# Gated top-k attention followed by causal attention and a mixture of experts

A Trainium2 kernel in raw Bass, and a series of changes to it. Each change is traced through the code, then its result is given.

The first function scores tokens with a small gating network and runs attention over selected tokens in two halves, n = 0 and n = 1, moving matmul results from eight PSUM banks to SBUF on the Scalar and Vector engines. The second function lists one trip's steps in `order_of_trip`, and `run` sends each engine through the same list, filtered by `kinds`, for b from -1 to 9. A trip overlaps causal attention of batch b, the expert layer of batch m = b - 1, the final norm of an earlier batch and the projections of the next. Matmuls run on the Tensor engine, exponentials and tanh on the Scalar engine, reductions and gating on the Vector engine, masking and sums on GpSimd, and loads, stores and row placement on the sync queue. Ordering between engines is by counted semaphores such as `spare_read`, `hid_ready` and `exp_ready`, whose targets are computed from trip and step numbers.

## The inputs

The reference program's inputs, by name, type and shape:

~~~text
L0_attn_x: float32 [8, 512, 128]
L0_attn_w_qkv: float32 [3072, 128]
L0_attn_w_out: float32 [128, 1024]
L0_attn_b_out: float32 [128]
L0_attn_ln_g: float32 [64]
L0_attn_ln_b: float32 [64]
L0_attn_w1: float32 [16, 64]
L0_attn_b1: float32 [16]
L0_attn_w2: float32 [1, 16]
L0_attn_b2: float32 [1]
L0_ffn_g1: float32 [128]
L0_ffn_Wq: float32 [128, 128]
L0_ffn_Wdkv: float32 [128, 64]
L0_ffn_Wuk: float32 [64, 128]
L0_ffn_Wuv: float32 [64, 128]
L0_ffn_Wo: float32 [128, 128]
L0_ffn_g2: float32 [128]
L0_ffn_gate_w: float32 [128, 8]
L0_ffn_w1: float32 [8, 128, 256]
L0_ffn_w2: float32 [8, 256, 128]
~~~

## The kernel

This version passes the check below. Parts that the changes do not touch are left out, as marked.

~~~python
from contextlib import ExitStack
import numpy as np
import concourse.bass as bass
from concourse import mybir
ALU = mybir.AluOpType
ACT = mybir.ActivationFunctionType
AX = mybir.AxisListType.X
F32 = mybir.dt.float32
F32R = mybir.dt.float32r
BF16 = mybir.dt.bfloat16
NEG_MAX = float(np.finfo(np.float32).min)
ds = bass.ds
B, T, D = 8, 512, 128
P = 128
C = T // P
NC = B * C
H, DH = 16, 64
INNER = H * DH
NI = INNER // P
TOPK = 32
HB = P // TOPK
NH = B // HB
GH = 16
GR0 = 32
LN_EPS = 1e-5
RMS_EPS = 1e-6
MH, MD = 16, 8
LAT = 64
NG = MH // 4
R = 32
SHIFT = 3 * MD
NE, EH = 8, 256
BIG = -1e30
class Chain:
    def __init__(self, eng, sem):
        self.eng, self.sem, self.n, self.base = eng, sem, 0, 0
    def __call__(self, ins):
        self.n += 1
        ins.then_inc(self.sem, 1)
        self.eng.wait_ge(self.sem, self.base + self.n)
def head_at(k):
    return 2 * (k % (H // 2)) + k // (H // 2)
def gated_attention(nc, keep, x, xT, wqkvT, woutT, b_out, ln_g, ln_b, w1gT, b1g, w2gT, b2g):
    X, ident, mhalf, r1 = keep["X"], keep["ident"], keep["mhalf"], keep["r1"]
    ctx = ExitStack()
    with ctx:
        def sb(name, shape, dt=F32):
            return ctx.enter_context(nc.sbuf_tensor(name, shape, dt))
        def sem(name):
            return ctx.enter_context(nc.semaphore(name))
        XT = sb("XT", [P, B * T])
        WQKV = sb("WQKV", [P, 3 * INNER])
        WOUT = sb("WOUT", [P, NI, D])
# ... lines 54 to 86 left out
        GR = sb("GR", [P, NC, 2 * TOPK + 1])
        SR = sb("SR", [P, NH, T])
# ... lines 89 to 91 left out
        QK = sb("QK", [P, 2 * NI, B * TOPK])
        V = sb("V", [P, NH, INNER])
        S0 = sb("S0", [P, NH, H, TOPK])
        mx = sb("mx", [P, NH, 6, H])
        BD = sb("BD", [P, H, P])
        BDT = sb("BDT", [P, H, P])
        OT = sb("OT", [P, NI, P])
# ... lines 99 to 109 left out
        bank = [ctx.enter_context(nc.psum_tensor(f"a{i}", [P, 512], F32)) for i in range(8)]
# ... lines 111 to 132 left out
        def _(sp):
            sp.dma_start(WQKV[:, 0:INNER], wqkvT[:, 0:INNER]).then_inc(ld_wq, 16)
            sp.dma_start(gcol[0:DH, :], ln_g).then_inc(ld_gate, 16)
            sp.dma_start(gcol[DH:P, :], ln_g).then_inc(ld_gate, 16)
            sp.dma_start(bcol[0:DH, :], ln_b).then_inc(ld_gate, 16)
            sp.dma_start(bcol[DH:P, :], ln_b).then_inc(ld_gate, 16)
            sp.dma_start(b2col[:, :], b2g).then_inc(ld_gate, 16)
            sp.wait_ge(zeroed, 1)
            for k in range(2):
                sp.dma_start(w1raw[DH * k:DH * k + DH, GR0 * k:GR0 * k + GH], w1gT).then_inc(ld_zero, 16)
                sp.dma_start(b1col[GR0 * k:GR0 * k + GH, :], b1g).then_inc(ld_zero, 16)
                sp.dma_start(w2col[GR0 * k:GR0 * k + GH, :], w2gT).then_inc(ld_zero, 16)
            for j in range(4):
                sp.dma_start(XT[:, 2 * T * j:2 * T * (j + 1)], xT[:, 2 * T * j:2 * T * (j + 1)]).then_inc(ld_xT[j], 16)
            sp.dma_start(X[:, :, :], x).then_inc(ld_x, 16)
            sp.dma_start(WQKV[:, INNER:3 * INNER], wqkvT[:, INNER:3 * INNER]).then_inc(ld_w, 16)
            sp.dma_start(WOUT[:, :, :], woutT.rearrange("(c p) d -> p c d", p=P)).then_inc(ld_w, 16)
            sp.dma_start(bout[:, :], b_out).then_inc(ld_w, 16)
            for tile, src in keep["loads"]:
                sp.dma_start(tile, src).then_inc(ld_next, 16)
            sp.wait_ge(ld_next, 16 * len(keep["loads"]))
# ... lines 154 to 201 left out
            def mean_square_root(b):
                pool.wait_ge(ms_ready, b + 1)
                cs = slice(C * b, C * b + C)
                pool.tensor_tensor(r1[:, cs], ve[:, cs], mhalf[:, cs], ALU.pow).then_inc(r1_ready, 1)
# ... lines 206 to 213 left out
        def _(pe):
# ... lines 215 to 220 left out
            def features(j):
                pe.wait_ge(ld_xT[j], 16)
                if j >= 2:
                    pe.wait_ge(f_sb, 2 * (j - 1))
                for k in range(2):
                    b = 2 * j + k
                    last = mm(bank[j % 2][DH * k:DH * k + DH, :], Wc[:, :], XT[:, T * b:T * b + T],
                              start=True, stop=True)
                last.then_inc(f_ps, 1)
# ... lines 230 to 273 left out
            for n in range(NH):
                for k in range(2):
                    if n == 1:
                        pe.wait_ge(v_sb, k + 1)
                    mm(bank[6 + k][:, :], Xc[:, P * n:P * n + P],
                       WQKV[:, 2 * INNER + 512 * k:2 * INNER + 512 * k + 512], start=True, stop=True).then_inc(v_ps, 1)
            for i in range(NI):
                last = mm(bank[4][:, B * i:B * i + B], WQKV[:, 2 * INNER + P * i:2 * INNER + P * i + P], xm[:, :],
# ... lines 282 to 284 left out
            for i in range(NI):
                mm(bank[5][0:B, 0:D], vmT[:, i, :], WOUT[:, i, :], start=(i == 0), stop=False)
            mm(bank[5][0:B, 0:D], ones8[:, :], bout[:, :], start=False, stop=True).then_inc(base_ps, 1)
            pe.wait_ge(base_sb, 1)
            for b in range(B):
# ... lines 290 to 335 left out
        def _(act):
            A = nc.scalar.activation
            own = Chain(act, act_own)
            for j in range(B // 2):
                act.wait_ge(f_ps, j + 1)
                if j >= 2:
                    act.wait_ge(g_ps, j - 1)
                A(Fc[:, j % 2, :], bank[j % 2][:, :], ACT.Copy).then_inc(f_sb, 1)
                A(sq[:, j % 2, :], bank[j % 2][:, :], ACT.Square).then_inc(f_sb, 1)
            for j in range(B // 2):
                act.wait_ge(g_used, j + 1)
                A(var[:, j, :], var[:, j, :], ACT.Sqrt).then_inc(std_ready, 1)
            for j in range(B // 2):
                act.wait_ge(hpre, j + 1)
                A(hid[:, j, :], hid[:, j, :], ACT.Gelu, bias=cbias[:, :]).then_inc(gelu, 1)
            act.wait_ge(sc_sb, 1)
            A(gv[:, :], scores[:, :], ACT.Sigmoid).then_inc(sig, 1)
            act.wait_ge(xs_ps, 1)
            for i in range(NI // 2, NI):
                act.wait_ge(qk_ps, i + 1)
                A(QK[:, 2 * i:2 * i + 2, :], bank[i % 4][:, :].rearrange("p (k t) -> p k t", k=2),
                  ACT.Copy).then_inc(k_sb, 1)
            for n in range(NH):
                for k in range(2):
                    act.wait_ge(v_ps, 2 * n + k + 1)
                    A(V[:, n, 512 * k:512 * k + 512], bank[6 + k][:, :], ACT.Copy).then_inc(v_sb, 1)
            def exponentials(n):
                act.wait_ge(s_shift, 2 * n + 1)
                A(mx[:, n, 1, :], mx[:, n, 0, :], ACT.Exp, scale=-1.0).then_inc(em, 1)
                act.wait_ge(s_shift, 2 * n + 2)
                A(S0[:, n, :, :], S0[:, n, :, :], ACT.Exp).then_inc(s_exp, 1)
            exponentials(0)
            for n in range(NH):
                for q in range(4):
                    act.wait_ge(bdT_ps, 4 * n + q + 1)
                    if n and q == 0:
                        act.wait_ge(o_ps, 1)
                    A(BDT[:, 4 * q:4 * q + 4, :], bank[4 * n + q][:, :].rearrange("p (k t) -> p k t", k=4),
                      ACT.Copy).then_inc(bdT_sb, 1)
                if n == 0:
                    exponentials(1)
                act.wait_ge(o_ps, n + 1)
                if n:
                    act.wait_ge(dl_ps, 1)
                for i in range(2):
                    A(OT[:, 4 * i:4 * i + 4, :], bank[4 * n + i][:, :].rearrange("p (k t) -> p k t", k=4),
                      ACT.Copy).then_inc(o_sb, 1)
            for b in range(B):
                act.wait_ge(off_ready, b + 1)
                for c in range(C):
                    i = C * b + c
                    last = A(X[:, i, :], y[:, i, :], ACT.Identity, scale=rs[:, i:i + 1], bias=off[:, i:i + 1])
                last.then_inc(x_ready, 1)
        @block.vector
        def _(dve):
            V_ = nc.vector
# ... lines 392 to 407 left out
            for j in range(B // 2):
                dve.wait_ge(g_ps, j + 1)
                V_.tensor_scalar(var[:, j, :], bank[6 + j % 2][0:64, :], LN_EPS, None, ALU.add).then_inc(g_used, 1)
            for j in range(B // 2):
                dve.wait_ge(std_ready, j + 1)
                own(V_.reciprocal(var[:, j, :], var[:, j, :]))
                V_.tensor_tensor(hid[:, j, :], bank[2 + j][0:64, :], var[:, j, :], ALU.mult).then_inc(hpre, 1)
            dve.wait_ge(sc_ps, 1)
            ins = V_.tensor_scalar(scores[:, :], bank[0][0:B, :], b2col[:, :], None, ALU.add)
# ... lines 417 to 425 left out
            own(V_.tensor_tensor(pos[:, :], pos[:, :], mask[:, :], ALU.mult))
            V_.tensor_scalar(slot[:, :], pos[:, :], -1.0, None, ALU.add).then_inc(slot_ready, 1)
            dve.wait_ge(slotT_ps, 1)
            V_.tensor_copy(slotT[:, :, :], bank[1][:, 0:B * C].rearrange("p (c b) -> p b c", b=B))
# ... lines 430 to 451 left out
            for i in range(NI // 2):
                dve.wait_ge(qk_ps, i + 1)
                V_.tensor_scalar(QK[:, 2 * i:2 * i + 2, :], bank[i % 4][:, :].rearrange("p (k t) -> p k t", k=2),
                                 DH ** -0.5, None, ALU.mult).then_inc(q_sb, 1)
            dve.wait_ge(vm_ps, 1)
            V_.tensor_copy(vmT[:, :, :], bank[4][:, 0:NI * B].rearrange("p (i b) -> p i b", b=B)).then_inc(vm_sb, 1)
# ... lines 458 to 464 left out
            for n in range(NH):
# ... lines 466 to 473 left out
                own(V_.tensor_reduce(m, S0[:, n, :, :], AX, ALU.max))
                V_.tensor_scalar(m, m, 0.0, None, ALU.max).then_inc(s_shift, 1)
                dve.wait_ge(s_shift, 2 * n + 1)
                V_.tensor_tensor(S0[:, n, :, :], S0[:, n, :, :], m.unsqueeze(2).broadcast_to([P, H, TOPK]),
                                 ALU.subtract).then_inc(s_shift, 1)
                dve.wait_ge(em, n + 1)
                dve.wait_ge(s_exp, n + 1)
# ... lines 481 to 495 left out
            def offset(b):
                dve.wait_ge(rstd_ready, b + 1)
                cs = slice(C * b, C * b + C)
                V_.scalar_tensor_tensor(out=off[:, cs], in0=mv[:, cs, 0], scalar=-1.0, in1=rs[:, cs],
                                        op0=ALU.mult, op1=ALU.mult).then_inc(off_ready, 1)
                own(V_.tensor_tensor(sqr[:, cs], rs[:, cs], rs[:, cs], ALU.mult))
                own(V_.tensor_tensor(sqr[:, cs], sqr[:, cs], mv[:, cs, 1], ALU.mult))
                V_.tensor_scalar(ve[:, cs], sqr[:, cs], RMS_EPS, None, ALU.add).then_inc(ms_ready, 1)
            for b in range(B):
                dve.wait_ge(at_ps, b + 1)
# ... lines 506 to 521 left out
SCORE_STEPS, WEIGHT_STEPS = 12, 12
SCORES = ([(c, h, 2) for c in (0, 1) for h in (0, 2)] + [(c, h, 1) for c in (2, 3) for h in range(4)])
WEIGHTS = ([(c, h, 1) for c in (0, 1) for h in range(4)] + [(c, h, 2) for c in (2, 3) for h in (0, 2)])
WEIGHED = [4, 8, 10, 12]
ADD_LAG = 4
UNIT_SLOTS = [18, 19, 20, 22, 23, 25, 26, 27, 29, 30, 31, 33, 34, 35, 37, 38, 39, 41, 42, 44, 45, 46]
SPARE = ("turn", "attnT", "project", "tokensT", "logits", "shiftT", "keys", "queries", "nextT", "qkv")
def order_of_trip():
    steps = []
    at = {
        0: [("here", "shift", 1)],
        1: [("here", "keys", 3)],
        2: [("here", "queries", 3), ("here", "place", 3)],
        3: [("here", "shiftT", 1), ("end", "add", NE - 1)],
        4: [("rest", "turn", 0), ("end", "norm", 0)],
        5: [("rest", "turn", 1)],
        6: [("ahead", "next", 0), ("rest", "turn", 2)],
        7: [("rest", "turn", 3), ("end", "norm root", 0)],
        8: [("ahead", "nextT", 0)],
        9: [("rest", "attnT", 0), ("end", "result", 0)],
        10: [("ahead", "qkv", 0), ("ahead", "parts", 0)],
        11: [("rest", "project", 0), ("rest", "statistics", 0)],
        12: [("rest", "moments", 0), ("ahead", "qkv", 1), ("here", "shift", 2),
             ("ahead", "parts", 1)],
        13: [("rest", "root", 0), ("ahead", "qkv", 2), ("ahead", "parts", 2)],
        14: [("rest", "scale", 0), ("rest", "residuals", 0)],
        15: [("here", "shiftT", 2)],
        16: [("rest", "tokensT", 0), ("rest", "split", 0)],
        17: [("ahead", "qkv", 3), ("ahead", "parts", 3)],
        18: [("rest", "logits", 0), ("rest", "rank", 0), ("ahead", "values", 0)],
        19: [("ahead", "keys", 4), ("rest", "compare", 0)],
        20: [("ahead", "queries", 4), ("ahead", "place", 4), ("rest", "count", 0)],
        21: [("rest", "combine", 0)],
        24: [("here", "shift", 3)],
        25: [("ahead", "keys", 5)],
        26: [("ahead", "queries", 5), ("ahead", "place", 5)],
        27: [("here", "shiftT", 3)],
        30: [("ahead", "values", 1)],
        36: [("ahead", "shift", 4)],
        37: [("ahead", "keys", 6)],
        38: [("ahead", "queries", 6), ("ahead", "place", 6)],
        39: [("ahead", "shiftT", 4)],
        42: [("ahead", "values", 2)],
    }
    units = [("hidden", 0)]
    for e in range(NE):
        units += [("hidden", k) for k in (2 * e + 1, 2 * e + 2) if k < 2 * NE - 1]
        units += [("hidden", 2 * NE - 1)] * (e == NE - 2) + [("down", e)]
    lagging = []
    def unit():
        if units:
            what = units.pop(0)
            steps.append(("rest",) + what)
            lagging.append([what, 0])
        for item in list(lagging):
            item[1] += 1
            if item[1] == 2:
                steps.append(("rest", {"hidden": "gate", "down": "sum"}[item[0][0]], item[0][1]))
                if item[0][0] == "hidden":
                    lagging.remove(item)
            elif item[1] == ADD_LAG:
                if item[0][1] < NE - 1:
                    steps.append(("rest", "add", item[0][1]))
                lagging.remove(item)
    for slot in range(NG * WEIGHT_STEPS):
# ... lines 587 to 596 left out
        for c in range(C):
            if (k - 1) % WEIGHT_STEPS == WEIGHED[c] % WEIGHT_STEPS and slot > 1:
                done = C * g + c - (C if k == 1 else 0)
                steps.append(("here", "value", done))
                if done % C == C - 1:
                    steps.append(("here", "heads", done // C))
        steps += at.get(slot, [])
        for _ in range(UNIT_SLOTS.count(slot)):
            unit()
    steps.append(("ahead", "maximum", 6 * SCORE_STEPS - 1))
    unit()
    steps += [("here", "value", NG * C - 1), ("here", "heads", NG - 1), ("ahead", "values", 3)]
    while units or lagging:
        unit()
    return steps
def causal_attention_and_experts(nc, keep, g2, gate_w, w1, w2, out):
# ... lines 613 to 616 left out
    with ctx:
        def sb(name, shape, dt=F32):
            return ctx.enter_context(nc.sbuf_tensor(name, shape, dt))
        def sem(name):
            return ctx.enter_context(nc.semaphore(name))
# ... lines 622 to 652 left out
        hid = sb("hid2", [P, 2, 2, T])
        tanh = sb("tanh", [P, 2, T])
        vstage = sb("vstage", [P, C, D])
        tTh, tTl = sb("tTh", [P, T], F32R), sb("tTl", [P, T], F32R)
        acc = sb("acc", [P, C, D])
        outb = sb("outb", [P, C, D])
        w1raw = prob[:, 0, :, :].rearrange("p a t -> p (a t)").rearrange("p (e h) -> p e h", e=NE)
        psS = ctx.enter_context(nc.psum_tensor("psS", [P, 2, 512], F32))
        psW = ctx.enter_context(nc.psum_tensor("psW", [P, 2, 512], F32))
        psV = ctx.enter_context(nc.psum_tensor("psV", [P, 512], F32))
        psHid = ctx.enter_context(nc.psum_tensor("psHid", [P, 512], F32))
        psY = ctx.enter_context(nc.psum_tensor("psY", [P, 512], F32))
        spare = ctx.enter_context(nc.psum_tensor("spare", [P, 512], F32))
        names = """ld_e const w_ps w_ready xr_ready spare_full spare_read v_placed qpad_in s_ps max_ready
            shift_ready shift_in st_ps exp_ready masked pv_done oT_sb high_ready prod_ready prod_used both_ready ms2_ready r2_ready t_ready
            tT_split lg_shift lg_exp comb_ready hid_ps tanh_ready hid_ready y_ps y_used ve3_ready rs3_ready
            out_ready out_done own_pool own_dve steps_dve steps_pool""".split()
        s = {n: sem(n) for n in names}
        full = order_of_trip()
        kinds = [[step[1:] for step in full if step[0] in parts] for parts in
                 (("ahead",), ("here", "ahead"), ("here", "rest", "ahead"), ("here", "rest", "end", "ahead"),
                  ("here", "rest", "end"), ("rest", "end"), ("end",))]
        uses = [sum(step[0] in SPARE for step in steps) for steps in kinds]
        def run(eng, trip, chain=None, meanwhile=None):
            used = 0
            for b in range(-1, 2):
                if b == 0 and meanwhile:
                    meanwhile()
                trip(kinds[b + 1], b, used)
                used += uses[b + 1]
            if chain:
                before, chain.n = chain.base + chain.n, 0
            with eng.Fori(2, B - 1) as b:
                if chain:
                    chain.base = before + (b - 2) * OWN_PER_TRIP
                trip(kinds[3], b, used + (b - 2) * uses[3])
            used += (B - 3) * uses[3]
            if chain:
                assert chain.n == OWN_PER_TRIP, chain.n
                chain.base, chain.n = before + (B - 3) * OWN_PER_TRIP, 0
            for b in range(B - 1, B + 2):
                trip(kinds[b - B + 5], b, used)
                used += uses[b - B + 5]
        def counter(steps, used):
            place = {step: used + i + 1 for i, step in enumerate(t for t in steps if t[0] in SPARE)}
            return lambda what, n=0: place[what, n]
        def projection_bank(steps, n):
            return spare if ("weight", 0) in steps else (spare, psV, psHid, psY)[n]
        def hidden_bank(steps, n):
            return (psHid[:, :], 1) if ("weight", 0) in steps else ((psHid[:, :], psW[:, 0, :])[n % 2], 2)
        def wait(eng, name, count):
            if not isinstance(count, int) or count > 0:
                eng.wait_ge(s[name], count)
        out_v = out.rearrange("b (c p) d -> p (b c) d", p=P)
        block = ctx.enter_context(nc.Block())
        @block.sync
        def _(sp):
            sp.dma_start(g2c[:, :], g2).then_inc(s["ld_e"], 16)
            sp.dma_start(wgate[:, :], gate_w).then_inc(s["ld_e"], 16)
            sp.dma_start(w1raw, w1.rearrange("e d h -> d e h")).then_inc(s["ld_e"], 16)
            sp.dma_start(wexp2[:, :, :, :], w2.rearrange("e (k p) d -> p e k d", p=P)).then_inc(s["ld_e"], 16)
            def trip(steps, b, used):
                use = counter(steps, used)
                for what, n in steps:
                    if what == "place":
                        sp.wait_ge(s["spare_read"], use("queries", n))
                        wait(sp, "st_ps", WEIGHT_STEPS * (NG * b + n - 3))
                        for a in range(4):
                            rows = slice(R * a, R * a + R)
                            sp.dma_start(qpad[rows, 4 * (n % NG) + a, :].bitcast(F32),
                                         qT[rows, n % NG, :].bitcast(F32)).then_inc(s["qpad_in"], 16)
                    elif what == "shiftT":
                        sp.wait_ge(s["spare_read"], use("shiftT", n))
                        wait(sp, "s_ps", SCORE_STEPS * (NG * b + n + 1))
                        for a in range(4):
                            row = R * a + SHIFT
                            sp.dma_start(qpad[row:row + 2, 4 * (n % NG) + a, :].bitcast(F32),
                                         shiftT[2 * a:2 * a + 2, n % 2, :].bitcast(F32)).then_inc(s["shift_in"], 16)
                    elif what == "result":
                        sp.wait_ge(s["out_ready"], b - 1)
                        sp.dma_start(out_v[:, ds(C * (b - 2), C), :], outb[:, :, :]).then_inc(s["out_done"], 16)
            run(sp, trip)
            sp.wait_ge(s["out_done"], 16 * B + 16)
        @block.gpsimd
        def _(pool):
            own = Chain(pool, s["own_pool"])
            own(pool.memset(va[:, :, :, :], 0.0))
            own(pool.memset(va[:, :, :, MD:MD + 1], 1.0))
            def trip(steps, b, used):
                use = counter(steps, used)
                m = b - 1
                for what, n in steps:
                    if what == "values":
                        pool.wait_ge(s["spare_read"], use("qkv", C - 1))
                        wait(pool, "pv_done", NG * C * b + C * n + C)
                        if not isinstance(b, int):
                            pool.sem_inc(s["steps_pool"], 1)
                        for c in range(C):
                            last = pool.tensor_copy(va[:, c, 4 * n:4 * n + 4, 0:MD],
                                                    vstage[:, c, 4 * MD * n:4 * MD * n + 4 * MD].rearrange(
                                                        "p (h m) -> p h m", m=MD))
                        last.then_inc(s["v_placed"], 1)
                    elif what == "root":
                        pool.wait_ge(s["ms2_ready"], m + 1)
                        pool.tensor_tensor(r2[:, :], ms2[:, :], mhalf[:, 0:C], ALU.pow).then_inc(s["r2_ready"], 1)
                    elif what == "residuals":
                        pool.wait_ge(s["spare_read"], use("project"))
                        wait(pool, "out_ready", m)
                        pool.tensor_tensor(acc[:, :, :], X[:, ds(C * m, C), :], x2[:, :, :],
                                           ALU.add).then_inc(s["both_ready"], 1)
                    elif what == "value":
                        g, kc = divmod(n, C)
                        pool.wait_ge(s["exp_ready"], WEIGHT_STEPS * (NG * b + g) + WEIGHED[kc])
                        if not isinstance(b, int):
                            pool.sem_inc(s["steps_pool"], 1)
                        blk = prob[:, n % 2, :, P * kc:P * kc + P]
                        pool.affine_select(out=blk, in_=blk, compare_op=ALU.is_ge, fill=0.0, base=0,
                                           pattern=[[0, 4], [1, P]], channel_multiplier=-1).then_inc(s["masked"], 1)
                    elif what == "add":
                        of = m if n < NE - 1 else m - 1
                        if n == 0:
                            pool.wait_ge(s["both_ready"], of + 1)
                        else:
                            pool.wait_ge(s["prod_used"], NE * of + n)
                        pool.wait_ge(s["y_used"], NE * of + n + 1)
                        pool.tensor_tensor(acc[:, :, :], acc[:, :, :], prod[:, n % 2, :, :],
                                           ALU.add).then_inc(s["prod_used"], 1)
                    elif what == "norm root":
                        pool.wait_ge(s["ve3_ready"], m)
                        pool.tensor_tensor(rs3[:, :], ve3[:, :], mhalf[:, 0:C], ALU.pow).then_inc(s["rs3_ready"], 1)
            run(pool, trip)
        @block.tensor
        def _(pe):
            mm, tr = nc.tensor.matmul, nc.tensor.transpose
            mm(psS[:, 0, 0:2 * D], wd[:, :], wu[:, :, :], start=True, stop=True).then_inc(s["w_ps"], 1)
            pe.wait_ge(s["w_ready"], 1)
            def trip(steps, b, used):
                use = counter(steps, used)
                m = b - 1
                for what, n in steps:
                    if what == "qkv" and ("weight", 0) not in steps:
                        wait(pe, "spare_read", use("nextT"))
                    elif what in SPARE:
                        wait(pe, "spare_read", use(what, n) - 1)
                    if what == "nextT":
                        pe.wait_ge(s["xr_ready"], b + 2)
# ... lines 799 to 801 left out
                    elif what == "qkv":
                        mm(projection_bank(steps, n)[:, 0:3 * D], xrT[:, P * n:P * n + P], wqkv[:, :], start=True,
                           stop=True).then_inc(s["spare_full"], 1)
                    elif what in ("keys", "queries"):
                        stack = ks if what == "keys" else qs
# ... lines 807 to 826 left out
                    elif what == "tokensT":
                        pe.wait_ge(s["t_ready"], m + 1)
                        for c in range(C):
                            last = tr(spare[:, P * c:P * c + P], t[:, c, :], ident[:, :])
                        last.then_inc(s["spare_full"], 1)
                    elif what == "logits":
                        for c in range(C):
                            last = mm(spare[:, NE * c:NE * c + NE], tT[:, P * c:P * c + P], wgate[:, :], start=True,
                                      stop=True)
                        last.then_inc(s["spare_full"], 1)
                    elif what == "hidden":
                        e, k = divmod(n, 2)
                        dst, back = hidden_bank(steps, n)
                        if n == 0:
                            pe.wait_ge(s["tT_split"], m + 1)
                        else:
                            wait(pe, "hid_ready", 2 * NE * m + n + 1 - back)
                        for i, (w, v) in enumerate(((w1h, tTh), (w1h, tTl), (w1l, tTh))):
                            last = mm(dst, w[:, e, P * k:P * k + P], v[:, :], start=(i == 0), stop=(i == 2))
                        last.then_inc(s["hid_ps"], 1)
                    elif what == "down":
                        pe.wait_ge(s["hid_ready"], 2 * NE * m + 2 * n + 2)
                        if n:
                            pe.wait_ge(s["y_used"], NE * m + n)
# ... lines 851 to 855 left out
                    elif what == "score":
# ... lines 857 to 859 left out
                        if i == 0:
                            pe.wait_ge(s["qpad_in"], 64 * (NG * b + u + 1))
                        wait(pe, "max_ready", NG * SCORE_STEPS * b + n - 1)
                        for j in range(heads):
                            dst = psS[:, n % 2, 256 * j:512]
# ... lines 865 to 875 left out
                    elif what == "weight":
                        g, i = divmod(n, WEIGHT_STEPS)
                        kc, first, heads = WEIGHTS[i]
                        if i == 0:
                            pe.wait_ge(s["shift_in"], 64 * (NG * b + g + 1))
                        wait(pe, "exp_ready", NG * WEIGHT_STEPS * b + n - 1)
                        q0 = min(P * kc, 256)
                        for j in range(heads):
# ... lines 884 to 886 left out
                    elif what == "value":
                        g, kc = divmod(n, C)
                        pe.wait_ge(s["masked"], NG * C * b + n + 1)
                        if kc == 0:
                            pe.wait_ge(s["v_placed"], NG * b + g + 1)
                            wait(pe, "oT_sb", NG * b + g)
                        for a in range(4):
                            last = mm(psV[R * a:R * a + R, P * kc:T], va[:, kc, 4 * g + a, :],
# ... lines 895 to 899 left out
        def _(act):
            A = nc.scalar.activation
            def trip(steps, b, used):
                use = counter(steps, used)
                m = b - 1
                for what, n in steps:
                    if what in ("nextT", "attnT", "tokensT", "keys", "queries", "shiftT"):
                        act.wait_ge(s["spare_full"], use(what, n))
                    if what == "nextT":
                        A(xrT[:, :], spare[:, :], ACT.Copy).then_inc(s["spare_read"], 1)
                    elif what == "parts":
                        act.wait_ge(s["spare_full"], use("qkv", n))
                        if isinstance(b, int) and b < 0 and n == 0:
                            act.wait_ge(s["const"], 1)
                        src = projection_bank(steps, n)
                        q, k = (src[:, D * i:D * i + D].rearrange("p (h m) -> p h m", m=MD).unsqueeze(
                            2).broadcast_to([P, MH, 2, MD]) for i in range(2))
                        A(qs[:, n, :, 0:2 * MD].rearrange("p h (j m) -> p h j m", j=2), q, ACT.Copy)
                        A(ks[:, n, :, :].rearrange("p h (j m) -> p h j m", j=2)[:, :, :, 0:MD], k, ACT.Copy)
                        if n == 0:
                            wait(act, "v_placed", NG * (b + 1))
                        A(vstage[:, n, :], src[:, 2 * D:3 * D], ACT.Copy).then_inc(s["high_ready"], 1)
                    elif what == "attnT":
                        A(attnT[:, :], spare[:, :], ACT.Copy).then_inc(s["spare_read"], 1)
                    elif what == "keys":
                        wait(act, "st_ps", WEIGHT_STEPS * (NG * b + n - 3))
                        A(kT[:, n % NG, :], spare[:, :], ACT.Copy).then_inc(s["spare_read"], 1)
                    elif what == "queries":
                        wait(act, "qpad_in", 64 * (NG * b + n - 3))
                        A(qT[:, n % NG, :], spare[:, :], ACT.Copy).then_inc(s["spare_read"], 1)
                    elif what == "shiftT":
                        wait(act, "shift_in", 64 * (NG * b + n - 1))
                        A(shiftT[:, n % 2, :], spare[0:8, :], ACT.Copy).then_inc(s["spare_read"], 1)
                    elif what == "tokensT":
                        A(tTh[:, :], spare[:, :], ACT.Copy)
                        A(tT[:, :], spare[:, :], ACT.Copy).then_inc(s["spare_read"], 1)
                    elif what == "combine":
                        act.wait_ge(s["lg_shift"], m + 1)
                        A(ex[:, :, :], lgx[:, :, :], ACT.Exp).then_inc(s["lg_exp"], 1)
                    elif what == "hidden":
                        act.wait_ge(s["hid_ps"], 2 * NE * m + n + 1)
                        A(tanh[:, n % 2, :], hidden_bank(steps, n)[0], ACT.Tanh, scale=0.5).then_inc(s["tanh_ready"], 1)
                    elif what == "heads":
                        act.wait_ge(s["pv_done"], NG * C * b + C * n + C)
                        if n == 0 and ("turn", 0) in steps:
                            act.wait_ge(s["spare_full"], use("turn", C - 1))
                        A(oT[:, n, :], psV[:, :], ACT.Copy).then_inc(s["oT_sb"], 1)
                    elif what == "weight":
                        g, i = divmod(n, WEIGHT_STEPS)
                        kc, first, heads = WEIGHTS[i]
                        if n == 0 and isinstance(b, int) and b == 0:
                            act.wait_ge(s["w_ready"], 2)
                        if first == 0:
                            wait(act, "pv_done", NG * C * b + C * g + kc - 1)
                        act.wait_ge(s["st_ps"], NG * WEIGHT_STEPS * b + n + 1)
                        skip = P * kc - min(P * kc, 256)
                        width = T - P * kc
                        src = psW[:, n % 2, :].rearrange("p (j t) -> p j t", j=heads)[:, :, skip:skip + width]
                        A(prob[:, kc % 2, first:first + heads, P * kc:T], src, ACT.Exp).then_inc(s["exp_ready"], 1)
            run(act, trip)
        @block.vector
        def _(dve):
            V = nc.vector
            own = Chain(dve, s["own_dve"])
            def trip(steps, b, used):
                use = counter(steps, used)
                m = b - 1
                for what, n in steps:
# ... lines 968 to 972 left out
                    elif what == "parts":
                        dve.wait_ge(s["high_ready"], C * (b + 1) + n + 1)
                        src = projection_bank(steps, n)
                        q, k = (src[:, D * i:D * i + D].rearrange("p (h m) -> p h m", m=MD) for i in range(2))
                        V.tensor_tensor(qs[:, n, :, 2 * MD:3 * MD], q, qs[:, n, :, 0:MD].bitcast(F32), ALU.subtract)
                        V.tensor_tensor(ks[:, n, :, MD:2 * MD], k, ks[:, n, :, 0:MD].bitcast(F32),
                                        ALU.subtract).then_inc(s["spare_read"], 1)
                    elif what == "maximum":
                        u, i = divmod(n, SCORE_STEPS)
                        c, first, heads = SCORES[i]
                        dve.wait_ge(s["s_ps"], NG * SCORE_STEPS * b + n + 1)
                        src = psS[:, n % 2, :].rearrange("p (j t) -> p j t", j=heads)[:, :, 0:P * (c + 1)]
                        V.tensor_reduce(negmax[:, u % 2, c, first:first + heads], src, AX, ALU.max,
                                        negate=True).then_inc(s["max_ready"], 1)
                    elif what == "shift":
                        dve.wait_ge(s["max_ready"], SCORE_STEPS * (NG * b + n + 1))
                        own(V.tensor_copy(shift[:, :, :, 0], negmax[:, n % 2, :, :]))
                        V.tensor_tensor(shift[:, :, :, 1], negmax[:, n % 2, :, :], shift[:, :, :, 0].bitcast(F32),
                                        ALU.subtract).then_inc(s["shift_ready"], 1)
                    elif what == "turn":
                        dve.wait_ge(s["spare_full"], use("turn", n))
                        src = spare[:, :].rearrange("p (h r) -> p h r", r=R)
                        own(V.reciprocal(rden[:, n, :], src[:, :, MD]))
                        V.tensor_tensor(attn[:, n, :].rearrange("p (h m) -> p h m", m=MD), src[:, :, 0:MD],
                                        rden[:, n, :].unsqueeze(2).broadcast_to([P, MH, MD]),
                                        ALU.mult).then_inc(s["spare_read"], 1)
                    elif what == "statistics":
                        dve.wait_ge(s["spare_full"], use("project"))
# ... lines 1001 to 1020 left out
                    elif what == "split":
                        dve.wait_ge(s["spare_read"], use("tokensT"))
                        V.tensor_tensor(tTl[:, :], tT[:, :], tTh[:, :].bitcast(F32),
                                        ALU.subtract).then_inc(s["tT_split"], 1)
                    elif what == "rank":
                        dve.wait_ge(s["spare_full"], use("logits"))
# ... lines 1027 to 1030 left out
                        V.tensor_tensor(lgx[:, :, :], lg[:, :, :], top1[:, :].unsqueeze(2).broadcast_to([P, C, NE]),
                                        ALU.subtract).then_inc(s["lg_shift"], 1)
                    elif what == "compare":
                        other = lg[:, :, :].unsqueeze(2).broadcast_to([P, C, NE, NE])
# ... lines 1035 to 1042 left out
                    elif what == "combine":
# ... lines 1044 to 1048 left out
                        V.tensor_tensor(comb[:, :, :], rank[:, :, :],
                                        wrec[:, :].unsqueeze(2).broadcast_to([P, C, NE]),
                                        ALU.mult).then_inc(s["comb_ready"], 1)
                    elif what == "gate":
                        e, k = divmod(n, 2)
# ... lines 1054 to 1056 left out
                        V.scalar_tensor_tensor(out=hid[:, e % 2, k, :], in0=tanh[:, n % 2, :], scalar=1.0,
                                               in1=hidden_bank(steps, n)[0], op0=ALU.add, op1=ALU.mult).then_inc(s["hid_ready"], 1)
                    elif what == "sum":
                        if n == 0:
                            dve.wait_ge(s["comb_ready"], m + 1)
                        wait(dve, "prod_used", NE * m + n - 1)
                        dve.wait_ge(s["y_ps"], NE * m + n + 1)
                        V.tensor_tensor(prod[:, n % 2, :, :], psY[:, :].rearrange("p (c d) -> p c d", d=D),
                                        comb[:, :, n:n + 1].broadcast_to([P, C, D]), ALU.mult).then_inc(s["y_used"], 1)
                    elif what == "norm":
                        dve.wait_ge(s["prod_used"], NE * m)
# ... lines 1068 to 1073 left out
                        own(last)
                        V.tensor_scalar(ve3[:, :], mv3[:, :, 1], LN_EPS, None, ALU.add).then_inc(s["ve3_ready"], 1)
                    elif what == "result":
                        dve.wait_ge(s["rs3_ready"], m)
                        dve.wait_ge(s["out_done"], 16 * m)
                        for c in range(C):
                            last = V.tensor_scalar(outb[:, c, :], acc[:, c, :], mv3[:, c, 0:1], rs3[:, c:c + 1],
# ... lines 1081 to 1084 left out
            dve.wait_ge(s["w_ps"], 1)
            V.tensor_scalar(wqkv[:, D:3 * D], psS[:, 0, 0:2 * D], g1c[:, :], None, ALU.mult)
            V.tensor_scalar(wqkv[:, 0:D], wqkv[:, 0:D], g1c[:, :], MD ** -0.5, ALU.mult,
                            ALU.mult).then_inc(s["w_ready"], 1)
            V.memset(qs[:, :, :, :].bitcast(F32), 0.0).then_inc(s["const"], 1)
            dve.wait_ge(s["const"], 1)
            def expert_weights():
                dve.wait_ge(s["ld_e"], 64)
                V.tensor_scalar(w1raw, w1raw, g2c[:, :], None, ALU.mult)
                V.tensor_scalar(wexp2[:, :, :, :], wexp2[:, :, :, :], 0.5, None, ALU.mult)
                V.memset(outb[:, 0, 0:1], 0.0).then_inc(s["out_done"], 16)
                own(V.tensor_scalar(wgate[:, :], wgate[:, :], g2c[:, :], None, ALU.mult))
                own(V.tensor_copy(w1h[:, :, :], w1raw))
                V.tensor_tensor(w1l[:, :, :], w1raw, w1h[:, :, :].bitcast(F32), ALU.subtract).then_inc(s["w_ready"], 1)
            run(dve, trip, own, expert_weights)
OWN_PER_TRIP = 21
PER_TRIP = 0
INPUTS = ["x", "xT", "wqkvT", "woutT", "b_out", "ln_g", "ln_b", "w1gT", "b1g", "w2gT", "b2g"]
INPUTS2 = ["g2", "gate_w", "w1", "w2"]
def program(nc, ins, out):
    with ExitStack() as ctx:
        def sb(name, shape, dt=F32):
            return ctx.enter_context(nc.sbuf_tensor(name, shape, dt))
# ... lines 1108 to 1124 left out
def kernel(**inputs):
# ... lines 1126 to 1154 left out
    for name, v in laid.items():
        arrays[f"in_{name}"] = v = np.ascontiguousarray(v)
        ins[name] = nc.dram_tensor(f"in_{name}", v.shape, mybir.dt.from_np(v.dtype), kind="ExternalInput").ap()
    out = nc.dram_tensor("out", tokens.shape, F32, kind="ExternalOutput").ap()
# ... lines 1159 to 1162 left out
~~~

## The check

Each version is built for the chip and then run in the instruction-level simulator with its race detector on. The run must end, and the outputs must be finite and agree with the reference within bounds. A version can fail by a data race (a PSUM bank conflict among them), a semaphore race, a deadlock, NaN or inf, wrong values, a read of memory that it has not written, or a refusal by the build. The simulator fills memory that was never written with NaN and refuses most reads of bytes that still belong to an earlier tile.

## Change 1, to the kernel above

~~~diff
--- before.py
+++ after.py
@@ -370,15 +370,13 @@
                     act.wait_ge(bdT_ps, 4 * n + q + 1)
                     if n and q == 0:
                         act.wait_ge(o_ps, 1)
-                    A(BDT[:, 4 * q:4 * q + 4, :], bank[4 * n + q][:, :].rearrange("p (k t) -> p k t", k=4),
+                    A(BDT[:, 4 * q:4 * q + 4, :], bank[q][:, :].rearrange("p (k t) -> p k t", k=4),
                       ACT.Copy).then_inc(bdT_sb, 1)
-                if n == 0:
-                    exponentials(1)
                 act.wait_ge(o_ps, n + 1)
                 if n:
                     act.wait_ge(dl_ps, 1)
                 for i in range(2):
-                    A(OT[:, 4 * i:4 * i + 4, :], bank[4 * n + i][:, :].rearrange("p (k t) -> p k t", k=4),
+                    A(OT[:, 4 * i:4 * i + 4, :], bank[4 + i][:, :].rearrange("p (k t) -> p k t", k=4),
                       ACT.Copy).then_inc(o_sb, 1)
             for b in range(B):
                 act.wait_ge(off_ready, b + 1)
~~~

The BDT copies on the Scalar engine now read `bank[q]` and the OT copies `bank[4 + i]` for both values of `n`, and the call `exponentials(1)` is removed. Two things are to be checked: whether the banks read are those the Tensor engine fills for each `n`, and whether `em` and `s_exp` reach every count the Vector engine waits for.

The removed OT line read `bank[4 * n + i]`. With the Tensor engine's code untouched, `o_ps` at 1 announces products in `bank[0]` and `bank[1]`, while banks 4 to 7 serve n = 1. The new line reads `bank[4 + i]` already at n = 0, after waits for `s_shift` at 2, `bdT_ps` at 4 and `o_ps` at 1. The Vector engine's n = 1 turn must bring scores into `S0[:, 1]` out of n = 1's PSUM banks: the Scalar block has no such copy, and the Trainium skill's PSUM page bars GpSimd and DMA. The Scalar wait behind that read was `s_shift` at 3, inside `exponentials(1)`, and it is gone. The same page counts two engines reading one bank and quadrant as a collision, so the OT copy from `bank[4]` races.

With one call left, `em` and `s_exp` stop at 1, while `dve.wait_ge(em, n + 1)` asks for 2 at n = 1. That hang is a second fault. It is met later, because the Vector engine's bank read precedes this wait.

Verdict: it fails with a data race.

Result: the version failed with a data race.

~~~text
PsumBankConflict: PSUM bank conflict (core 0): Activation READ(a4) and the earlier DVE READ(a4) both use PSUM bank 4, partitions 0-31, and nothing orders them: the earlier instruction is DVE instruction #84 and engine Activation is only synchronized with DVE instructions through #83. Two engines may not access one 2048-byte PSUM bank within the same 32-partition quadrant at the same time, reads included and whether or not their bytes overlap (here partitions 0-31 on DVE and 0-127 on Activation): the bank is one single-ported RAM per partition and the hardware does not arbitrate. On trn2 the NEFF runs to completion and NRT reports TRAINIUM_NC_ERROR_TYPE_PSUM_COLLISION (NRT_EXEC_COMPLETED_WITH_ERR, code 1004), a colliding read can return corrupted data and a colliding Activation or DVE write is mostly dropped; measured for every pairing of a PE write, an Activation read or write and a DVE read or write in one block, clean across quadrants and across banks. Order the two with a semaphore wait, or put them on different banks. (neuron-cc's scheduler fences such pairs, in a pass concourse does not run; Tile serializes the accesses to each PSUM bank.)
[cut]
~~~

## Change 2, to the kernel above

~~~diff
--- before.py
+++ after.py
@@ -526,7 +526,7 @@
 ADD_LAG = 4
 UNIT_SLOTS = [18, 19, 20, 22, 23, 25, 26, 27, 29, 30, 31, 33, 34, 35, 37, 38, 39, 41, 42, 44, 45, 46]
 SPARE = ("turn", "attnT", "project", "tokensT", "logits", "shiftT", "keys", "queries", "nextT", "qkv")
-def order_of_trip():
+def order_of_trip(alone=False):
     steps = []
     at = {
         0: [("here", "shift", 1)],
@@ -538,7 +538,7 @@
         6: [("ahead", "next", 0), ("rest", "turn", 2)],
         7: [("rest", "turn", 3), ("end", "norm root", 0)],
         8: [("ahead", "nextT", 0)],
-        9: [("rest", "attnT", 0), ("end", "result", 0)],
+        9: [("first", "prepare", 0), ("rest", "attnT", 0), ("end", "result", 0)],
         10: [("ahead", "qkv", 0), ("ahead", "parts", 0)],
         11: [("rest", "project", 0), ("rest", "statistics", 0)],
         12: [("rest", "moments", 0), ("ahead", "qkv", 1), ("here", "shift", 2),
@@ -546,7 +546,7 @@
         13: [("rest", "root", 0), ("ahead", "qkv", 2), ("ahead", "parts", 2)],
         14: [("rest", "scale", 0), ("rest", "residuals", 0)],
         15: [("here", "shiftT", 2)],
-        16: [("rest", "tokensT", 0), ("rest", "split", 0)],
+        16: [("first", "prepare", 1), ("rest", "tokensT", 0), ("rest", "split", 0)],
         17: [("ahead", "qkv", 3), ("ahead", "parts", 3)],
         18: [("rest", "logits", 0), ("rest", "rank", 0), ("ahead", "values", 0)],
         19: [("ahead", "keys", 4), ("rest", "compare", 0)],
@@ -554,19 +554,19 @@
         21: [("rest", "combine", 0)],
         24: [("here", "shift", 3)],
         25: [("ahead", "keys", 5)],
-        26: [("ahead", "queries", 5), ("ahead", "place", 5)],
+        26: [("first", "prepare", 2), ("ahead", "queries", 5), ("ahead", "place", 5)],
         27: [("here", "shiftT", 3)],
         30: [("ahead", "values", 1)],
         36: [("ahead", "shift", 4)],
         37: [("ahead", "keys", 6)],
         38: [("ahead", "queries", 6), ("ahead", "place", 6)],
-        39: [("ahead", "shiftT", 4)],
+        39: [("first", "prepare", 3), ("ahead", "shiftT", 4)],
         42: [("ahead", "values", 2)],
     }
-    units = [("hidden", 0)]
+    units = []
     for e in range(NE):
-        units += [("hidden", k) for k in (2 * e + 1, 2 * e + 2) if k < 2 * NE - 1]
-        units += [("hidden", 2 * NE - 1)] * (e == NE - 2) + [("down", e)]
+        upto = min(2 * NE, 2 * e + (4 if alone or e == NE - 2 else 3))
+        units += [("hidden", k) for k in range(sum(u[0] == "hidden" for u in units), upto)] + [("down", e)]
     lagging = []
     def unit():
         if units:
@@ -656,7 +656,7 @@
         tTh, tTl = sb("tTh", [P, T], F32R), sb("tTl", [P, T], F32R)
         acc = sb("acc", [P, C, D])
         outb = sb("outb", [P, C, D])
-        w1raw = prob[:, 0, :, :].rearrange("p a t -> p (a t)").rearrange("p (e h) -> p e h", e=NE)
+        w1raw = hid[:, :, :, :].rearrange("p a k t -> p (a k t)").rearrange("p (e h) -> p e h", e=NE)
         psS = ctx.enter_context(nc.psum_tensor("psS", [P, 2, 512], F32))
         psW = ctx.enter_context(nc.psum_tensor("psW", [P, 2, 512], F32))
         psV = ctx.enter_context(nc.psum_tensor("psV", [P, 512], F32))
@@ -670,8 +670,9 @@
         s = {n: sem(n) for n in names}
         full = order_of_trip()
         kinds = [[step[1:] for step in full if step[0] in parts] for parts in
-                 (("ahead",), ("here", "ahead"), ("here", "rest", "ahead"), ("here", "rest", "end", "ahead"),
+                 (("ahead",), ("here", "ahead", "first"), ("here", "rest", "ahead"), ("here", "rest", "end", "ahead"),
                   ("here", "rest", "end"), ("rest", "end"), ("end",))]
+        kinds[5] = [step[1:] for step in order_of_trip(alone=True) if step[0] in ("rest", "end")]
         uses = [sum(step[0] in SPARE for step in steps) for steps in kinds]
         def run(eng, trip, chain=None, meanwhile=None):
             used = 0
@@ -699,7 +700,8 @@
         def projection_bank(steps, n):
             return spare if ("weight", 0) in steps else (spare, psV, psHid, psY)[n]
         def hidden_bank(steps, n):
-            return (psHid[:, :], 1) if ("weight", 0) in steps else ((psHid[:, :], psW[:, 0, :])[n % 2], 2)
+            return (psHid[:, :], 1) if ("weight", 0) in steps else (
+                (psHid[:, :], psW[:, 0, :], psW[:, 1, :], psS[:, 0, :])[n % 4], 4)
         def wait(eng, name, count):
             if not isinstance(count, int) or count > 0:
                 eng.wait_ge(s[name], count)
@@ -707,10 +709,11 @@
         block = ctx.enter_context(nc.Block())
         @block.sync
         def _(sp):
-            sp.dma_start(g2c[:, :], g2).then_inc(s["ld_e"], 16)
-            sp.dma_start(wgate[:, :], gate_w).then_inc(s["ld_e"], 16)
-            sp.dma_start(w1raw, w1.rearrange("e d h -> d e h")).then_inc(s["ld_e"], 16)
-            sp.dma_start(wexp2[:, :, :, :], w2.rearrange("e (k p) d -> p e k d", p=P)).then_inc(s["ld_e"], 16)
+            def expert_weights():
+                sp.dma_start(g2c[:, :], g2).then_inc(s["ld_e"], 16)
+                sp.dma_start(wgate[:, :], gate_w).then_inc(s["ld_e"], 16)
+                sp.dma_start(w1raw, w1.rearrange("e d h -> d e h")).then_inc(s["ld_e"], 16)
+                sp.dma_start(wexp2[:, :, :, :], w2.rearrange("e (k p) d -> p e k d", p=P)).then_inc(s["ld_e"], 16)
             def trip(steps, b, used):
                 use = counter(steps, used)
                 for what, n in steps:
@@ -731,7 +734,7 @@
                     elif what == "result":
                         sp.wait_ge(s["out_ready"], b - 1)
                         sp.dma_start(out_v[:, ds(C * (b - 2), C), :], outb[:, :, :]).then_inc(s["out_done"], 16)
-            run(sp, trip)
+            run(sp, trip, meanwhile=expert_weights)
             sp.wait_ge(s["out_done"], 16 * B + 16)
         @block.gpsimd
         def _(pool):
@@ -830,6 +833,8 @@
                             last = tr(spare[:, P * c:P * c + P], t[:, c, :], ident[:, :])
                         last.then_inc(s["spare_full"], 1)
                     elif what == "logits":
+                        if isinstance(b, int) and b == 1:
+                            pe.wait_ge(s["w_ready"], 2)
                         for c in range(C):
                             last = mm(spare[:, NE * c:NE * c + NE], tT[:, P * c:P * c + P], wgate[:, :], start=True,
                                       stop=True)
@@ -937,6 +942,7 @@
                         act.wait_ge(s["lg_shift"], m + 1)
                         A(ex[:, :, :], lgx[:, :, :], ACT.Exp).then_inc(s["lg_exp"], 1)
                     elif what == "hidden":
+                        wait(act, "hid_ready", 2 * NE * m + n - 1)
                         act.wait_ge(s["hid_ps"], 2 * NE * m + n + 1)
                         A(tanh[:, n % 2, :], hidden_bank(steps, n)[0], ACT.Tanh, scale=0.5).then_inc(s["tanh_ready"], 1)
                     elif what == "heads":
~~~

`w1raw` moves from `prob` to `hid`, its loads start after the first trip, and the trip without weight steps rotates hidden products over four banks in a new unit order. Two things are to be checked: whether `psW` and `psS` have no pending reader when `hidden_bank` hands them out, and whether `w1raw` is loaded and fully used before a gate writes `hid`.

Hidden steps without weight steps occur only at b = 8, where m = 7 and n = 0 to 3 take `psHid`, `psW[:, 0]`, `psW[:, 1]` and `psS[:, 0]`. Product 0 waits for `tT_split` at 8. The Vector engine raises it behind every `maximum` of trip 7 in its strict FIFO, and after the Scalar engine's `tokensT`, which stands behind every exponential of trip 7. No reader of `psW` or `psS` is pending.

From n = 4 on, product n waits for `hid_ready` at 112 + n - 3, raised by gate n - 4, the bank's last reader. `tanh` has only two halves, and the new Scalar wait for 112 + n - 1 requires gate n - 2.

`hid` holds 2 × 2 × 512 = 2,048 values per partition and `w1raw` needs 8 × 256 = 2,048. Before trip 0 the Vector engine's `expert_weights` waits for `ld_e` at 64, four loads of 16, and its last read of `w1raw` raises `w_ready` to 2. Gates enter at b = 1, behind it in that queue, and `logits` waits for the same count.

Verdict: it passes the check.

Result: the version passed the check.

## Change 3, on top of change 2

~~~diff
--- before.py
+++ after.py
@@ -600,6 +600,9 @@
                 steps.append(("here", "value", done))
                 if done % C == C - 1:
                     steps.append(("here", "heads", done // C))
+        for item in [item for item in lagging if item[0][0] == "hidden"]:
+            steps.append(("rest", "gate", item[0][1]))
+            lagging.remove(item)
         steps += at.get(slot, [])
         for _ in range(UNIT_SLOTS.count(slot)):
             unit()
@@ -953,8 +956,6 @@
                     elif what == "weight":
                         g, i = divmod(n, WEIGHT_STEPS)
                         kc, first, heads = WEIGHTS[i]
-                        if n == 0 and isinstance(b, int) and b == 0:
-                            act.wait_ge(s["w_ready"], 2)
                         if first == 0:
                             wait(act, "pv_done", NG * C * b + C * g + kc - 1)
                         act.wait_ge(s["st_ps"], NG * WEIGHT_STEPS * b + n + 1)
@@ -983,6 +984,18 @@
                         V.tensor_tensor(qs[:, n, :, 2 * MD:3 * MD], q, qs[:, n, :, 0:MD].bitcast(F32), ALU.subtract)
                         V.tensor_tensor(ks[:, n, :, MD:2 * MD], k, ks[:, n, :, 0:MD].bitcast(F32),
                                         ALU.subtract).then_inc(s["spare_read"], 1)
+                    elif what == "prepare":
+                        if n == 0:
+                            dve.wait_ge(s["ld_e"], 64)
+                            V.tensor_scalar(wgate[:, :], wgate[:, :], g2c[:, :], None, ALU.mult)
+                            own(V.tensor_scalar(w1raw, w1raw, g2c[:, :], None, ALU.mult))
+                        elif n == 1:
+                            V.tensor_scalar(wexp2[:, :, :, :], wexp2[:, :, :, :], 0.5, None, ALU.mult)
+                        elif n == 2:
+                            own(V.tensor_copy(w1h[:, :, :], w1raw))
+                        else:
+                            V.tensor_tensor(w1l[:, :, :], w1raw, w1h[:, :, :].bitcast(F32),
+                                            ALU.subtract).then_inc(s["w_ready"], 1)
                     elif what == "maximum":
                         u, i = divmod(n, SCORE_STEPS)
                         c, first, heads = SCORES[i]
@@ -1094,15 +1107,8 @@
                             ALU.mult).then_inc(s["w_ready"], 1)
             V.memset(qs[:, :, :, :].bitcast(F32), 0.0).then_inc(s["const"], 1)
             dve.wait_ge(s["const"], 1)
-            def expert_weights():
-                dve.wait_ge(s["ld_e"], 64)
-                V.tensor_scalar(w1raw, w1raw, g2c[:, :], None, ALU.mult)
-                V.tensor_scalar(wexp2[:, :, :, :], wexp2[:, :, :, :], 0.5, None, ALU.mult)
-                V.memset(outb[:, 0, 0:1], 0.0).then_inc(s["out_done"], 16)
-                own(V.tensor_scalar(wgate[:, :], wgate[:, :], g2c[:, :], None, ALU.mult))
-                own(V.tensor_copy(w1h[:, :, :], w1raw))
-                V.tensor_tensor(w1l[:, :, :], w1raw, w1h[:, :, :].bitcast(F32), ALU.subtract).then_inc(s["w_ready"], 1)
-            run(dve, trip, own, expert_weights)
+            V.memset(outb[:, 0, 0:1], 0.0).then_inc(s["out_done"], 16)
+            run(dve, trip, own)
 OWN_PER_TRIP = 21
 PER_TRIP = 0
 INPUTS = ["x", "xT", "wqkvT", "woutT", "b_out", "ln_g", "ln_b", "w1gT", "b1g", "w2gT", "b2g"]
~~~

The expert-weight preparation on the Vector engine becomes four `prepare` steps in trip 0, the Scalar engine's `w_ready` wait goes, and pending gates are emitted before each slot's listed steps. Two things are to be checked: whether all prepared weights are complete before their first Tensor-engine read, and whether each gate still follows the `down` that last read its half of `hid`.

Only `kinds[1]`, at b = 0, takes "first", so `prepare` 0 to 3 run at slots 9, 16, 26 and 39 of trip 0. Step 0 waits for `ld_e` at 64. The `own` calls finish the scaling of `w1raw` before the copy to `w1h`, and that copy before the subtraction that raises `w_ready` to 2. The Vector queue is strict FIFO, so `wgate` and `wexp2` are scaled by then. The Tensor engine's `logits` at b = 1 waits for 2, and `hidden` and `down` follow it. The Scalar exponentials write `prob`, which no longer holds `w1raw`, so they need no such wait.

Gate n = 2e + k writes `hid[:, e % 2, k, :]`, last read by `down` e - 2. Both unit orders, 0 1 2 d0 3 4 d1 and 0 1 2 3 d0 4 5 d1, place product 2e behind that `down`. The gate reads `tanh`, written after `hid_ps` counts product n, and the Trainium skill's TensorE page states that matmuls complete in program order. The earlier emission still leaves each gate behind its product.

Verdict: it passes the check.

Result: the version passed the check.

## Change 4, on top of change 3

~~~diff
--- before.py
+++ after.py
@@ -600,9 +600,6 @@
                 steps.append(("here", "value", done))
                 if done % C == C - 1:
                     steps.append(("here", "heads", done // C))
-        for item in [item for item in lagging if item[0][0] == "hidden"]:
-            steps.append(("rest", "gate", item[0][1]))
-            lagging.remove(item)
         steps += at.get(slot, [])
         for _ in range(UNIT_SLOTS.count(slot)):
             unit()
@@ -712,11 +709,10 @@
         block = ctx.enter_context(nc.Block())
         @block.sync
         def _(sp):
-            def expert_weights():
-                sp.dma_start(g2c[:, :], g2).then_inc(s["ld_e"], 16)
-                sp.dma_start(wgate[:, :], gate_w).then_inc(s["ld_e"], 16)
-                sp.dma_start(w1raw, w1.rearrange("e d h -> d e h")).then_inc(s["ld_e"], 16)
-                sp.dma_start(wexp2[:, :, :, :], w2.rearrange("e (k p) d -> p e k d", p=P)).then_inc(s["ld_e"], 16)
+            sp.dma_start(g2c[:, :], g2).then_inc(s["ld_e"], 16)
+            sp.dma_start(wgate[:, :], gate_w).then_inc(s["ld_e"], 16)
+            sp.dma_start(w1raw, w1.rearrange("e d h -> d e h")).then_inc(s["ld_e"], 16)
+            sp.dma_start(wexp2[:, :, :, :], w2.rearrange("e (k p) d -> p e k d", p=P)).then_inc(s["ld_e"], 16)
             def trip(steps, b, used):
                 use = counter(steps, used)
                 for what, n in steps:
@@ -737,7 +733,7 @@
                     elif what == "result":
                         sp.wait_ge(s["out_ready"], b - 1)
                         sp.dma_start(out_v[:, ds(C * (b - 2), C), :], outb[:, :, :]).then_inc(s["out_done"], 16)
-            run(sp, trip, meanwhile=expert_weights)
+            run(sp, trip)
             sp.wait_ge(s["out_done"], 16 * B + 16)
         @block.gpsimd
         def _(pool):
@@ -836,8 +832,6 @@
                             last = tr(spare[:, P * c:P * c + P], t[:, c, :], ident[:, :])
                         last.then_inc(s["spare_full"], 1)
                     elif what == "logits":
-                        if isinstance(b, int) and b == 1:
-                            pe.wait_ge(s["w_ready"], 2)
                         for c in range(C):
                             last = mm(spare[:, NE * c:NE * c + NE], tT[:, P * c:P * c + P], wgate[:, :], start=True,
                                       stop=True)
~~~

The early emission of gates is undone, the expert-weight loads return to the start of the sync block, and the Tensor engine's `w_ready` wait before `logits` is removed. Two things are to be checked: whether the loads into `w1raw` meet no other use of `hid`, and whether another wait orders the reads of `wgate`, `w1h`, `w1l` and `wexp2` after their preparation.

`w1raw` is a view of `hid`, and its load is one of four that together bring `ld_e` to 64. `prepare` 0 waits for 64 on the Vector engine in trip 0, and `prepare` 3 makes the last read of `w1raw` there. "rest" steps enter with `kinds[2]` at b = 1, so every gate that writes `hid` stands behind both in the Vector queue, and its wait for `tanh_ready` follows product 0, which waits for `tT_split` at 1, raised by the Vector engine behind both. `down` reads `hid` only after `hid_ready` counts its gates.

`logits` is in `SPARE`, so the Tensor engine waits for `spare_read` at `use("logits") - 1`. That number includes the four `turn` steps of trip 1, slots 4 to 7, whose increments the Vector engine raises behind `prepare` 3 of trip 0, slot 39. The wait therefore covers `wgate`. Product 0 further waits for `tT_split` at 1, raised by the Vector engine's `split` of trip 1, which covers `w1h` and `w1l`; `wexp2` is read by `down`, later still.

A gate again follows the unit after its product, so gate n - 2 precedes product n, and the Scalar wait on `hid_ready` at `2 * NE * m + n - 1` can be met.

Verdict: it passes the check.

Result: the version passed the check.

## Change 5, on top of change 2

~~~diff
--- before.py
+++ after.py
@@ -600,6 +600,9 @@
                 steps.append(("here", "value", done))
                 if done % C == C - 1:
                     steps.append(("here", "heads", done // C))
+        for item in [item for item in lagging if item[0][0] == "hidden"]:
+            steps.append(("rest", "gate", item[0][1]))
+            lagging.remove(item)
         steps += at.get(slot, [])
         for _ in range(UNIT_SLOTS.count(slot)):
             unit()
@@ -942,7 +945,6 @@
                         act.wait_ge(s["lg_shift"], m + 1)
                         A(ex[:, :, :], lgx[:, :, :], ACT.Exp).then_inc(s["lg_exp"], 1)
                     elif what == "hidden":
-                        wait(act, "hid_ready", 2 * NE * m + n - 1)
                         act.wait_ge(s["hid_ps"], 2 * NE * m + n + 1)
                         A(tanh[:, n % 2, :], hidden_bank(steps, n)[0], ACT.Tanh, scale=0.5).then_inc(s["tanh_ready"], 1)
                     elif what == "heads":
~~~

Pending gates are now emitted before each slot's listed steps, and the Scalar engine no longer waits on `hid_ready` before writing `tanh`. Two things are to be checked: whether the remaining waits keep `tanh[:, n % 2, :]` from being overwritten before gate `n - 2` has read it in every trip, and whether each gate still follows the `down` that last read its half of `hid`.

Where a trip has weight steps, `back` is 1: product n waits for `hid_ready` at 16m + n, which is gate n - 1, so the Scalar engine's `hid_ps` wait carries gate n - 2 with it. At b = 8, m is 7 and `back` is 4. Product 2 waits for 112 + 2 + 1 - 4 = 111, a count the trip before has already passed, and it goes into `psW[:, 1, :]`, free of gate 0's `psHid`.

The Scalar engine then waits only for `hid_ps` at 115 and writes `tanh[:, 0, :]`. Gate 0 reads that half and raises `hid_ready` to 113, a count no product asks for before product 4. Emitting gate 0 ahead of product 1 changes its place in the Vector engine's queue, and engines order one another only through semaphores. The write of `tanh` for n = 2 can overtake gate 0's read.

The halves of `hid` stay safe: product 2e follows `down` e - 2 in both unit orders, and matmuls complete in program order. The race is on `tanh` alone.

Verdict: it fails with a data race.

Result: the version failed with a data race.

~~~text
RaceCondition: Single-core race (core 0)
WRITE(tanh) without proper synchronization with prior op READ(tanh) which is DVE instruction #1319, but this WRITE is only synchronized with DVE instructions through #1315.
Prior Instruction I-7053 : DVE TensorScalarPtr wait:S[tanh_ready]>=113 out=[dt.float32@hid2_set:[[2048, 128], [1, 512]]] in=[dt.float32@tanh_set:[[1024, 128], [1, 512]], 1, dt.float32@psHid_set:[[512, 128], [1, 512]]] op0=AluOpType.add reverse0=False op1=AluOpType.mult reverse1=False apply_transpose=False is_tensor_scalar_addr=False is_scalar_tensor_tensor=True is_tensor_tensor_scan=False negate_second_output=False  update:S[hid_ready]++1
[cut]
~~~
